# A change to a kernel

A Trainium2 kernel in raw Bass. Each change is traced through the code before it is run; then its result is given, and at the end why.

## The inputs

From the reference program:

~~~python
kernel_name = 'mk_flamingo_gated_d1_seqx_r2_8cf811'
~~~

The reference program's inputs, by name, type and shape:

~~~text
x: float32 [2, 2048, 512]
ctx_1024: float32 [2, 77, 512]
mask_BxS_ff1: float32 [2, 2048]
mask_BxS2_ik0: int32 [2, 77]
g_xattn: float32 [1]
g_ffn: float32 [1]
L0_xattn_Ws: float32 [512, 512]
L0_xattn_W: float32 [512, 512]
L0_xattn_w: float32 [512, 1]
L0_xattn_b: float32 [1, 512]
L0_xattn_Wcw: float32 [1, 512]
L0_xattn_bcw: float32 [1]
L0_xattn_Wcb: float32 [1, 512]
L0_xattn_bcb: float32 [1]
L0_ffn_clip_x: float32 [1]
L0_ffn_clip_down: float32 [1]
L0_ffn_w_gate: float32 [1408, 512]
L0_ffn_w_up: float32 [1408, 512]
L0_ffn_w_down: float32 [512, 1408]
~~~

## The kernel

This version passes the check below. Parts that the changes do not touch are left out, as marked.

~~~python
import concourse.bass as bass
from concourse import mybir
from contextlib import ExitStack
def flamingo_gated_block(nc, x, ctx_in, q_mask, g_xattn, g_ffn, Ws, W, w, b, Wcw, bcw, Wcb, bcb,
                         clip_x, clip_down, w_gate, w_up, w_down, out, h_spill):
    f32 = mybir.dt.float32
    bf16 = mybir.dt.bfloat16
    i32 = mybir.dt.int32
    ALU = mybir.AluOpType
    ACT = mybir.ActivationFunctionType
    AX = mybir.AxisListType.X
    B, S, D = x.shape
    T = ctx_in.shape[1]
    I = w_gate.shape[0]
    P = 128
    TILES = B * S // P
    BT = S // P
    EC = D // P
    IC = I // P
    RB = B * S // 512
    BTL = 4
    SLOTS = 6
    SPILLED = RB - SLOTS
    NEG = -1e30
    PAD = -3e38
    EPS = 1e-5
    QMAX = 127.0
    MAGIC = 12582912.0
    PIECES = B * EC * T
    PER_B = EC * T
    UNIT, NSLOT = 3, 3
    RING = UNIT * NSLOT
    NUNIT = -(-PIECES // UNIT)
    EARLY = 2 * UNIT
    KG = -(-T // 32)
# ... lines 36 to 41 left out
    with stack:
        def sb(name, shape, dt=f32):
            return stack.enter_context(nc.sbuf_tensor(name, shape, dt))
        def sem(name):
            return stack.enter_context(nc.semaphore(name))
# ... lines 47 to 64 left out
        FIT = EC * I // D
        def x_first(i):
            return early[:, i * D:(i + 1) * D] if i < FIT else late[:, (i - FIT) * D:(i - FIT + 1) * D]
        aux = sb("aux", [P, 7680])
        w_sb = aux[:, 0:2048].rearrange("p (k e) -> p k e", k=EC)
        xs = aux[:, 2048:4096].rearrange("p (s c) -> p s c", s=4)
        wstage = aux[:, 4096:4096 + I]
        wq_sb = aux[:, 5504:5504 + I // 2].bitcast(bf16)
        txtT = aux[:, 4096:4096 + EC * B * T].rearrange("p (k n) -> p k n", k=EC)
        wcb_bc = aux[:, 4736:4736 + 2 * EC * P].rearrange("p (c k m) -> p c k m", c=2, k=EC)
        prod = aux[:, 6272:6272 + 2 * Q4 * KG * 32].rearrange("p (c t n) -> p c t n", c=2, t=Q4)
        sd_bc = aux[:, 4096:4608].rearrange("p (k c) -> p k c", k=EC)
# ... lines 77 to 84 left out
        ident = sb("ident", [P, P])
        identb = sb("identb", [P, P], bf16)
        bcast = sb("bcast", [P, P])
        atxt = sb("atxt", [P, EC, B * T])
        crow = sb("crow", [P, 2, B, KG * 32])
        wslide = sb("wslide", [P, EC, 63])
        rows16 = sb("rows16", [4 * EC, P])
# ... lines 92 to 102 left out
        rstd = sb("rstd", [P, TILES])
        ta = sb("ta", [P, TILES])
        tb = sb("tb", [P, TILES])
        mxn = sb("mxn", [P, TILES])
        mstd = sb("mstd", [P, TILES])
        smx = sb("smx", [P, Q4, Q4])
        block_sums = sb("block_sums", [P, 3, Q4])
        soft = sb("soft", [P, 3, TILES])
        num, den = soft[:, 0:2, :], soft[:, 2, :]
        gate_ws = sb("gate_ws", [P, 2, TILES])
        resA = sb("resA", [P, TILES])
        resB = sb("resB", [P, TILES])
        alpha = sb("alpha", [P, TILES])
        beta = sb("beta", [P, TILES])
        gmax = sb("gmax", [P, 4])
        wsc = sb("wsc", [P, 4])
        sgu = sb("sgu", [P, IC, 2])
        sgux = sb("sgux", [P, IC, 2])
        sd = sb("sd", [P, EC])
        hm = sb("hm", [P, RB * IC])
        ps = stack.enter_context(nc.psum_tensor("ps", [P, 8 * 512], f32))
        def bank(k):
            return ps[:, k * 512:(k + 1) * 512]
        def bankb(k):
            return bank(k).bitcast(bf16)
        TB, FB, WB, AB, SOFTB = (3, 4), (5, 6), (7, 4), (2, 0, 1, 7), (3, 4, 5, 6)
        y_ready = sem("y_ready")
        out_stored = [sem(f"out_stored{k}") for k in range(3)]
        x_in = [sem(f"x_in{k}") for k in range(BT // 2)]
        xs_in = [sem(f"xs_in{k}") for k in range(4)]
        w_in = [sem(f"w_in{k}") for k in range(2)]
        ws_in = [sem(f"ws_in{k}") for k in range(2)]
        text_in = sem("text_in")
        wq_ready = sem("wq_ready")
        wt_in = sem("wt_in")
        alpha_ready = sem("alpha_ready")
        xu_ready = sem("xu_ready")
        xt_in = [sem(f"xt_in{k}") for k in range(3)]
        h_ready = sem("h_ready")
        h_stored = [sem(f"h_stored{k}") for k in range(SPILLED)]
        x1_ready = sem("x1_ready")
        hq_low = sem("hq_low")
        hq_ready = sem("hq_ready")
        h_loaded = [sem(f"h_loaded{k}") for k in range(SPILLED)]
        cols_in = sem("cols_in")
        cols_transposed = sem("cols_transposed")
        cols_ready = sem("cols_ready")
        pool_step = sem("pool_step")
        consts_ready = sem("consts_ready")
        wslide_ready = sem("wslide_ready")
        scal_in = sem("scal_in")
        mask_in = sem("mask_in")
# ... lines 155 to 158 left out
        projected = sem("projected")
        xnT_ready = sem("xnT_ready")
        feat_ready = sem("feat_ready")
        max_ready = sem("max_ready")
# ... lines 163 to 179 left out
        xn_ready = sem("xn_ready")
        wc_spread = sem("wc_spread")
        txt_transposed = sem("txt_transposed")
        txt_copied = sem("txt_copied")
        txt_projected = sem("txt_projected")
        atxt_ready = sem("atxt_ready")
        crow_projected = sem("crow_projected")
        crow_ready = sem("crow_ready")
        rho_copied = sem("rho_copied")
        rho_transposed = sem("rho_transposed")
        smx_ready = sem("smx_ready")
        soft_step = sem("soft_step")
        wt_step = sem("wt_step")
        wq_transposed = sem("wq_transposed")
        wq_copied = sem("wq_copied")
        mstd_step = sem("mstd_step")
        sd_spread = sem("sd_spread")
        max_spread = sem("max_spread")
        max_transposed = sem("max_transposed")
        sd_transposed = sem("sd_transposed")
        scol_ready = sem("scol_ready")
        down_done = sem("down_done")
        block = stack.enter_context(nc.Block())
        order2 = list(range(SPILLED, RB)) + list(range(SPILLED))
        slot2 = [rb % SLOTS for rb in range(SPILLED, RB)] + [SPILLED % SLOTS + k for k in range(SPILLED)]
        cuts = ((0, 3), (3, 6), (6, 9), (9, IC))
        NC = len(cuts)
        LAG = RING + 1
        MAX0_AT = {8 + 2 * i: i for i in range(BT)}
        STATS_AT = {84 + 4 * i: i for i in range(BT)}
        CHAIN_AT = 150
        NORM_AT = {172 + 7 * i: i for i in range(BT)}
        MAX1_AT = {at + 2: i for at, i in NORM_AT.items()}
        COPY_AT = {at + LAG: i for at, i in NORM_AT.items()}
        FEAT_AT = {}
        for ph in range(1, B * EC):
            first = (ph - 1) * T
            turns = {3: (2, 4, 14, 16), 4: (14, 16, 30, 58)}.get(ph, (24, 26, 38, 40))
            for part in range(Q4):
                FEAT_AT[first + turns[part]] = (ph, part)
        FEAT_COPY_AT = {at + LAG: f for at, f in FEAT_AT.items()}
        JOBS = [("gu", i) for i in range(IC)] + [("d", i) for i in range(EC)]
        NJOB = len(JOBS)
        QUANT_AT = dict(zip((50, 64, 80, 96, 112, 128, 200, 220, 262, 365, 378, 400, 445, 475, 522), range(NJOB)))
        WT_AT = {at + 1: j for at, j in QUANT_AT.items()}
        WCOPY_AT = {at + 1 + LAG: j for at, j in QUANT_AT.items()}
        WT_BYTES = [16 if kind == "d" else 32 for kind, _ in JOBS]
        RHO_AT = PER_B + RING
        SHIFT_AT = {PER_B + 14 + UNIT * c: c for c in range(Q4)}
        EXP_AFTER = {at // UNIT + 2: c for at, c in SHIFT_AT.items()}
        SUMS_AT = {at + 24: c for at, c in SHIFT_AT.items()}
        MSTD_AT, SD_AT = 530, 545
        def store_out(sp, n):
            rb, j = order2[n // 4], n % 4
            sp.wait_ge(y_ready, n + 1)
            sp.dma_start(out_rows[(4 * rb + j) * P:(4 * rb + j + 1) * P, :], y[:, n % 3, :])\
              .then_inc(out_stored[n % 3], 16)
        @block.sync
        def _(sp):
            def x_pair(g):
                for i in (2 * g, 2 * g + 1):
                    sp.dma_start(x_first(i), x_rows[i * P:(i + 1) * P, :]).then_inc(x_in[g], 16)
            def text_weights(part, cols):
                sp.dma_start(ws_sb[:, :, cols], Ws.rearrange("(k p) e -> p k e", p=P)[:, :, cols]).then_inc(ws_in[part], 16)
            def feat_weights(part, cols):
                sp.dma_start(w_sb[:, :, cols], W.rearrange("(k p) e -> p k e", p=P)[:, :, cols]).then_inc(w_in[part], 16)
            sp.dma_start(rows16[0:EC, :], w.rearrange("(k p) o -> k (p o)", p=P)).then_inc(cols_in, 16)
            for c, src in enumerate((b, Wcw, Wcb)):
                sp.dma_start(rows16[EC * (c + 1):EC * (c + 2), :], src.rearrange("o (k p) -> (o k) p", p=P))\
                  .then_inc(cols_in, 16)
            sp.dma_start(txt, ctx_in.rearrange("b t d -> t b d")).then_inc(text_in, 16)
            x_pair(0)
            x_pair(1)
            text_weights(0, slice(0, P))
            feat_weights(0, slice(0, P))
            for g in range(2, BT // 2):
                x_pair(g)
            text_weights(1, slice(P, D))
            feat_weights(1, slice(P, D))
            def x_again(n):
                i = n % BT
                sp.dma_start(xs[:, i % 4, :], x_rows[(BT + i) * P:(BT + i + 1) * P, :]).then_inc(xs_in[i % 4], 16)
            def weight_in(job):
                kind, row = JOBS[job]
                if kind == "d":
                    sp.dma_start(wstage[:, :], w_down[row * P:(row + 1) * P, :]).then_inc(wt_in, 16)
                else:
                    sp.dma_start(wstage[:, 0:D], w_gate[row * P:(row + 1) * P, :]).then_inc(wt_in, 16)
                    sp.dma_start(wstage[:, D:2 * D], w_up[row * P:(row + 1) * P, :]).then_inc(wt_in, 16)
            for n in range(4):
                x_again(n)
            sp.wait_ge(crow_projected, 1)
            weight_in(0)
            for p in range(PIECES):
                if p in STATS_AT:
                    i = STATS_AT[p]
                    sp.wait_ge(stats_ready, BT + i + 1)
                    x_again(i + 4)
                if p in MAX1_AT and MAX1_AT[p] + 4 < BT:
                    i = MAX1_AT[p]
                    sp.wait_ge(max_ready, i + 1)
                    sp.wait_ge(xn_transposed, BT + i + 1)
                    x_again(i + 4)
                if p in QUANT_AT and QUANT_AT[p] + 1 < NJOB:
                    sp.wait_ge(wq_ready, QUANT_AT[p] + 1)
                    weight_in(QUANT_AT[p] + 1)
            sp.wait_ge(max_ready, BT)
            sp.wait_ge(xn_transposed, TILES)
            for n in range(TILES):
                if n >= 3:
                    sp.wait_ge(xu_ready, n - 2)
                sp.dma_start(xt[:, n % 3, :], x_rows[n * P:(n + 1) * P, :]).then_inc(xt_in[n % 3], 16)
                r, c = n // 4 - 2, n % 4
                if 0 <= r < SPILLED:
                    sp.wait_ge(h_ready, IC * (r + 1))
                    cut = slice(*cuts[c])
                    sp.dma_start(h_spill[r][:, cut, :], h_slots[:, r, cut, :]).then_inc(h_stored[r], 16)
            for n in range(TILES):
                q, j = n // 4, n % 4
                rb = order2[q]
                m = TILES + n
                sp.wait_ge(x1_ready, n - 2) if n >= 3 else sp.wait_ge(xu_ready, TILES - 2 + n)
                sp.dma_start(xt[:, m % 3, :], x_rows[(4 * rb + j) * P:(4 * rb + j + 1) * P, :])\
                  .then_inc(xt_in[m % 3], 16)
# ... lines 304 to 317 left out
        def _(pool):
# ... lines 319 to 323 left out
            pool.wait_ge(pool_step, 3)
            nc.gpsimd.tensor_copy(identb[:, :], ident[:, :]).then_inc(consts_ready, 1)
            nc.gpsimd.memset(crow[:, :, :, :], 0.0).then_inc(consts_ready, 1)
            pool.wait_ge(cols_ready, 1)
            nc.gpsimd.tensor_copy(wslide[:, :, 31:32], wcol.unsqueeze(2)).then_inc(wslide_ready, 1)
            for c, src in enumerate((g_xattn, g_ffn, clip_x, clip_down, bcw, bcb)):
                pool.dma_start(scal[:, c:c + 1], src.partition_broadcast(P)).then_inc(scal_in, 16)
            for part in range(Q4):
                for k in range(KG):
                    n = min(32, T - 32 * k)
                    pool.dma_start(maski[32 * part:32 * part + n, k, :], q_mask[:, 32 * k:32 * k + n].rearrange("b g -> g b"),
                                   allow_slow_non_contiguous=True).then_inc(mask_in, 16)
        @block.scalar
        def _(act):
            def copy_first(i):
                act.wait_ge(xn_transposed, i + 1)
                nc.scalar.activation(xnT[:, :, i * P:(i + 1) * P], bank(TB[i % 2]).rearrange("p (k c) -> p k c", k=EC),
                                     ACT.Identity).then_inc(xnT_ready, 1)
            def copy_feat_first(part):
                act.wait_ge(projected, part + 1)
                nc.scalar.activation(feat[:, 0, part * 512:(part + 1) * 512], bank(FB[part % 2]), ACT.Identity)\
                  .then_inc(feat_ready, 1)
            def early_tanh(part):
                act.wait_ge(feat_ready, part + 1)
                act.wait_ge(atxt_ready, 1)
                cols = slice(part * 512, (part + 1) * 512)
                for t in range(EARLY):
                    last = nc.scalar.activation(ring[:, t, cols], feat[:, 0, cols], ACT.Tanh, bias=atxt[:, 0, t:t + 1])
                    if part == Q4 - 1 and t % UNIT == UNIT - 1:
                        last.then_inc(tanh_done, 1)
# ... lines 354 to 365 left out
            def exp_scores(bt, c):
                act.wait_ge(shifted, Q4 * bt + c + 1)
                nc.scalar.activation(e_sb[:, c, :], e_sb[:, c, :], ACT.Exp).then_inc(exp_done, 1)
            for u in range(EARLY // UNIT, NUNIT):
                n = min(UNIT, PIECES - u * UNIT)
                at = UNIT * (u % NSLOT)
                act.wait_ge(sums_ready, u * UNIT + n - EARLY)
                nc.scalar.activation(ring[:, at:at + n, :], ring[:, at:at + n, :], ACT.Tanh).then_inc(tanh_done, 1)
                if u in EXP_AFTER:
                    exp_scores(0, EXP_AFTER[u])
# ... lines 376 to 384 left out
            def scale_x(n):
                act.wait_ge(xt_in[n % 3], 16 * (n // 3 + 1))
                if n >= 2:
                    act.wait_ge(xq_ready, n - 1)
                nc.scalar.activation(xu[:, n % 2, :], xt[:, n % 3, :], ACT.Identity, bias=beta[:, n:n + 1],
                                     scale=alpha[:, n:n + 1]).then_inc(xu_ready, 1)
            def copy_xqT(n):
                rb, j = n // 4, n % 4
                act.wait_ge(xq_transposed, n + 1)
                if rb >= 2 and j == 0:
                    act.wait_ge(up_done, IC * (rb - 1))
                nc.scalar.activation(xqT[:, rb % 2, :, j * P:(j + 1) * P],
                                     bankb(6 + n % 2)[:, 0:D].rearrange("p (k c) -> p k c", k=EC),
                                     ACT.Identity).then_inc(xqT_ready, 1)
# ... lines 399 to 416 left out
            def scale_h(q, j):
                if q >= SLOTS and j == 0:
                    act.wait_ge(h_loaded[q - SLOTS], 16 * NC)
                part = h_slots[:, slot2[q], :, j * P:(j + 1) * P]
                nc.scalar.activation(part, part, ACT.Copy, scale=gmax[:, 3:4], bias=MAGIC).then_inc(hu_ready, 1)
            def residual(n):
                m = TILES + n
                rb, j = order2[n // 4], n % 4
                g = 4 * rb + j
                act.wait_ge(xt_in[m % 3], 16 * (m // 3 + 1))
                if n >= 4:
                    act.wait_ge(y_ready, n - 3)
                nc.scalar.activation(x1[:, n % 4, :], xt[:, m % 3, :], ACT.Identity, bias=resB[:, g:g + 1],
                                     scale=resA[:, g:g + 1]).then_inc(x1_ready, 1)
# ... lines 431 to 438 left out
        def _(dve):
            steps = [0]
            def link(ins):
                steps[0] += 1
                ins.then_inc(dve_step, 1)
                dve.wait_ge(dve_step, steps[0])
            v = nc.vector
            def move(dst, src):
                return v.tensor_scalar(dst, src, 1.0, None, ALU.mult)
            def chained(lead, ops):
                for k, op in enumerate(ops):
                    if k:
                        dve.wait_ge(dve_chain, lead + k)
                    ins = op()
                    ins.then_inc(dve_chain, 1)
            def rsqrt_ops(o, a, tmp):
                ops = [lambda: v.tensor_scalar(tmp.bitcast(i32), a.bitcast(i32), 1, None, ALU.logical_shift_right),
                       lambda: v.tensor_scalar(o.bitcast(i32), tmp.bitcast(i32), -1.0, float(0x5f3759df),
                                               ALU.mult, ALU.add)]
                for _ in range(3):
                    ops += [lambda: v.tensor_tensor(tmp, o, o, ALU.mult),
                            lambda: v.scalar_tensor_tensor(tmp, tmp, -0.5, a, ALU.mult, ALU.mult),
                            lambda: v.scalar_tensor_tensor(o, tmp, 1.5, o, ALU.add, ALU.mult)]
                return ops
            def mean_rstd_ops(s):
                st, mn, vr, rs, a, c = bn[:, s, :], mean[:, s], var[:, s], rstd[:, s], ta[:, s], tb[:, s]
                return [lambda: v.tensor_tensor(mn, st[:, :, 1], st[:, :, 4], ALU.add),
                        lambda: v.tensor_scalar(mn, mn, 0.5, None, ALU.mult),
                        lambda: v.tensor_tensor(a, st[:, :, 1], st[:, :, 4], ALU.subtract),
                        lambda: v.scalar_tensor_tensor(a, a, 0.25, a, ALU.mult, ALU.mult),
                        lambda: v.tensor_tensor(c, st[:, :, 2], st[:, :, 5], ALU.add),
                        lambda: v.scalar_tensor_tensor(vr, c, 1.0 / D, a, ALU.mult, ALU.add),
                        lambda: v.tensor_scalar(c, vr, EPS, None, ALU.add)] + rsqrt_ops(rs, c, a)
            STAT = 7 + 2 + 3 * 3
            def stats_of(src, i):
                v.bn_stats(bn[:, i, :], src).then_inc(stats_ready, 1)
            def block_stats(first, n, turn):
                dve.wait_ge(stats_ready, first + n)
                chained(STAT * turn, mean_rstd_ops(slice(first, first + n)))
            def normalise(buf, i, turn):
                dve.wait_ge(dve_chain, STAT * (turn + 1))
                v.tensor_scalar(buf, buf, mean[:, i:i + 1], rstd[:, i:i + 1], ALU.subtract, ALU.mult)\
                 .then_inc(xn_ready, 1)
            def row_max(buf, i):
                dve.wait_ge(xn_ready, i + 1)
                return v.tensor_reduce(mxn[:, i:i + 1], buf, AX, ALU.max, apply_absolute_value=True)
            v.memset(negm[:, :, :], PAD)
            dve.wait_ge(cols_transposed, 1)
            v.tensor_copy(cols16[:, :, :], bank(7)[:, 0:4 * EC].rearrange("p (c k) -> p c k", c=4))\
             .then_inc(cols_ready, 1)
            dve.wait_ge(txt_transposed, 1)
            v.tensor_copy(txtT[:, 0:2, :], bank(0)[:, 0:2 * B * T].rearrange("p (k n) -> p k n", k=2))
            v.tensor_copy(txtT[:, 2:4, :], bank(1)[:, 0:2 * B * T].rearrange("p (k n) -> p k n", k=2))\
             .then_inc(txt_copied, 1)
            def first_stats(g0, g1, turn):
                for g in range(g0, g1):
                    dve.wait_ge(x_in[g], 32)
                    for i in (2 * g, 2 * g + 1):
                        stats_of(x_first(i), i)
                block_stats(2 * g0, 2 * (g1 - g0), turn)
                for i in range(2 * g0, 2 * g1):
                    normalise(x_first(i), i, turn)
            def text_bias(e):
                dve.wait_ge(txt_projected, e + 1)
                v.tensor_scalar(atxt[:, e, :], bank(AB[e])[:, 0:B * T],
                                bcol[:, e:e + 1], None, ALU.add).then_inc(atxt_ready, 1)
            first_stats(0, 2, 0)
            first_stats(2, 4, 1)
            text_bias(0)
            first_stats(4, BT // 2, 2)
            dve.wait_ge(cols_ready, 1)
            v.tensor_copy(wcb_bc, cwcol.unsqueeze(3).to_broadcast([P, 2, EC, P])).then_inc(wc_spread, 1)
            dve.wait_ge(mask_in, 16 * Q4 * KG)
            full = T // 32
            v.tensor_scalar(negm[:, 0:full, :], maski[:, 0:full, :], -NEG, NEG, ALU.mult, ALU.add)
            for part in range(Q4):
                rows = slice(32 * part, 32 * part + T - 32 * full)
                v.tensor_scalar(negm[rows, full:KG, :], maski[rows, full:KG, :], -NEG, NEG, ALU.mult, ALU.add)
            for e in range(1, EC):
                text_bias(e)
            dve.wait_ge(crow_projected, 1)
            dve.wait_ge(consts_ready, 2)
            v.tensor_copy(crow[:, :, :, 0:T], bank(TB[0])[:, 0:2 * B * T].rearrange("p (c b t) -> p c b t", c=2, b=B))\
             .then_inc(crow_ready, 1)
            def add_text(p):
                ph, t = p // T, p % T
                bt, e = ph // EC, ph % EC
                if p >= RING:
                    dve.wait_ge(scored, p - RING + 1)
                v.tensor_scalar(ring[:, p % RING, :], feat[:, ph % 2, :], atxt[:, e, bt * T + t:bt * T + t + 1], None,
                                ALU.add).then_inc(sums_ready, 1)
            def copy_xnT(i):
                dve.wait_ge(xn_transposed, BT + i + 1)
                dve.wait_ge(projected, Q4 * EC)
                v.tensor_copy(xnT[:, :, i * P:(i + 1) * P], bank(TB[i % 2]).rearrange("p (k c) -> p k c", k=EC))\
                 .then_inc(xnT_ready, 1)
            def copy_feat(ph, part):
                n = Q4 * ph + part
                dve.wait_ge(projected, n + 1)
                move(feat[:, ph % 2, part * 512:(part + 1) * 512], bank(FB[n % 2])).then_inc(feat_ready, 1)
            def soft_rho(bt):
                dve.wait_ge(scored, PER_B * (bt + 1))
                for k in range(KG):
                    v.tensor_scalar(rho_sb[:, k, :], bank(k), negm[:, k, bt:bt + 1], None, ALU.add).then_inc(rho_copied, 1)
            def by_tile(t):
                return t.rearrange("p (k r g) -> p r k g", k=KG, r=Q4)
            def soft_shift(bt, c):
                n = Q4 * bt + c
                dve.wait_ge(rho_transposed, n + 1)
                scores = by_tile(bank(SOFTB[c])[:, 0:KG * P])
                v.tensor_reduce(smx[:, c, :], scores, mybir.AxisListType.XY, ALU.max).then_inc(smx_ready, 1)
                dve.wait_ge(smx_ready, n + 1)
                v.tensor_tensor(e_sb[:, c, :].rearrange("p (r k g) -> p r k g", r=Q4, k=KG), scores,
                                smx[:, c, :].unsqueeze(2).unsqueeze(3).to_broadcast([P, Q4, KG, 32]),
                                ALU.subtract).then_inc(shifted, 1)
            def soft_sums(bt, c):
                n = Q4 * bt + c
                dve.wait_ge(exp_done, n + 1)
                e3 = e_sb[:, c, :].rearrange("p (r t) -> p r t", r=Q4)
                cr = crow[:, :, bt, :]
                v.tensor_tensor(prod, e3.unsqueeze(1).to_broadcast([P, 2, Q4, KG * 32]),
                                cr.unsqueeze(2).to_broadcast([P, 2, Q4, KG * 32]), ALU.mult).then_inc(soft_step, 1)
# ... lines 561 to 565 left out
                dve.wait_ge(soft_step, 3 * n + 2)
                tiles = soft[:, :, BT * bt:BT * (bt + 1)].rearrange("p n (r c) -> p n r c", c=Q4)
                move(tiles[:, :, :, c], block_sums[:, :, :]).then_inc(soft_step, 1)
            def quantise_weights(job):
                kind, row = JOBS[job]
                parts, width = (1, I) if kind == "d" else (2, 2 * D)
                lead = 4 * job
                step = width // parts
                whole = wstage[:, 0:width]
                dve.wait_ge(wt_in, sum(WT_BYTES[:job + 1]))
                def scaled():
                    for c in range(parts):
                        part = wstage[:, c * step:(c + 1) * step]
                        last = v.tensor_scalar(part, part, wsc[:, 2 + c:3 + c], MAGIC, ALU.mult, ALU.add)
                    return last
                for k, op in enumerate((
                        lambda: v.tensor_reduce(wsc[:, 0:parts], whole.rearrange("p (c d) -> p c d", c=parts), AX,
                                                ALU.max, apply_absolute_value=True),
                        lambda: v.tensor_scalar(wsc[:, 0:parts], wsc[:, 0:parts], 1.0 / QMAX, None, ALU.mult),
                        lambda: v.reciprocal(wsc[:, 2:2 + parts], wsc[:, 0:parts]),
                        scaled)):
                    if k:
                        dve.wait_ge(wt_step, lead + k)
                    op().then_inc(wt_step, 1)
                dve.wait_ge(wt_step, lead + 4)
                if job:
                    dve.wait_ge(wq_transposed, job)
                v.tensor_scalar(wq_sb[:, 0:width], whole, MAGIC, QMAX, ALU.subtract, ALU.min).then_inc(wq_ready, 1)
                if kind == "d":
                    move(sd[:, row:row + 1], wsc[:, 0:1])
                else:
                    move(sgu[:, row, :], wsc[:, 0:2])
            def copy_weights(job):
                kind, row = JOBS[job]
                cols = slice(row * P, (row + 1) * P)
                dve.wait_ge(wq_transposed, job + 1)
                if kind == "d":
                    move(wd[:, 0:8, cols], bankb(WB[0]).rearrange("p (j c) -> p j c", j=8))
                    move(wd[:, 8:IC, cols], bankb(WB[1])[:, 0:(IC - 8) * P]
                         .rearrange("p (j c) -> p j c", j=IC - 8)).then_inc(wq_copied, 1)
                else:
                    move(wgu8[:, :, cols], bankb(WB[0]).rearrange("p (j c) -> p j c", j=2 * EC)).then_inc(wq_copied, 1)
            for p in range(EARLY, PIECES):
                if p in MAX0_AT:
                    i = MAX0_AT[p]
                    row_max(x_first(i), i)
                if p in STATS_AT:
                    i = STATS_AT[p]
                    dve.wait_ge(xs_in[i % 4], 16 * (i // 4 + 1))
                    stats_of(xs[:, i % 4, :], BT + i)
                if p == CHAIN_AT:
                    block_stats(BT, BT, 3)
                if p in COPY_AT:
                    copy_xnT(COPY_AT[p])
                if p in NORM_AT:
                    i = NORM_AT[p]
                    dve.wait_ge(xs_in[i % 4], 16 * (BT // 4 + i // 4 + 1))
                    normalise(xs[:, i % 4, :], BT + i, 3)
                if p in MAX1_AT:
                    i = MAX1_AT[p]
                    row_max(xs[:, i % 4, :], BT + i).then_inc(max_ready, 1)
                if p in FEAT_COPY_AT:
                    ph, part = FEAT_COPY_AT[p]
                    copy_feat(ph, part)
                if p in WCOPY_AT:
                    copy_weights(WCOPY_AT[p])
                if p in QUANT_AT:
                    quantise_weights(QUANT_AT[p])
                if p == RHO_AT:
                    soft_rho(0)
                if p in SHIFT_AT:
                    soft_shift(0, SHIFT_AT[p])
                if p in SUMS_AT:
                    soft_sums(0, SUMS_AT[p])
                if p == MSTD_AT:
                    v.tensor_scalar(mstd[:, :], var[:, :], EPS, None, ALU.add).then_inc(mstd_step, 1)
                    dve.wait_ge(mstd_step, 1)
                    v.tensor_tensor(mstd[:, :], mstd[:, :], rstd[:, :], ALU.mult).then_inc(mstd_step, 1)
                    dve.wait_ge(mstd_step, 2)
                    v.tensor_tensor(mstd[:, :], mstd[:, :], mxn[:, :], ALU.mult)
                    dve.wait_ge(gates_ready, 1)
                    v.tensor_scalar(sig[:, :], sig[:, :], 1.0, None, ALU.add).then_inc(mstd_step, 1)
                    dve.wait_ge(mstd_step, 3)
                    v.reciprocal(sig[:, :], sig[:, :])
                if p == SD_AT:
                    v.tensor_copy(sd_bc, sd[:, :].unsqueeze(2).to_broadcast([P, EC, P])).then_inc(sd_spread, 1)
                if p == SD_AT + LAG + 1:
                    dve.wait_ge(sd_transposed, 1)
                    v.tensor_copy(scol, bank(TB[0])).then_inc(scol_ready, 1)
                if p % T == 0:
                    dve.wait_ge(feat_ready, Q4 * (p // T + 1))
                if p == EARLY:
                    dve.wait_ge(feat_ready, Q4)
                    dve.wait_ge(atxt_ready, EC)
                add_text(p)
            soft_rho(1)
            for c in range(Q4):
                soft_shift(1, c)
            for c in range(Q4):
                soft_sums(1, c)
            dve.wait_ge(soft_step, 3 * Q4 * B)
            link(v.reciprocal(den[:, :], den[:, :]))
            v.tensor_tensor(num[:, :, :], num[:, :, :], den[:, :].unsqueeze(1).to_broadcast([P, 2, TILES]), ALU.mult)\
             .then_inc(soft_done, 1)
            dve.wait_ge(ws_ready, 1)
            link(v.tensor_tensor(ta[:, :], gate_ws[:, 0, :], rstd[:, :], ALU.mult))
            link(v.tensor_scalar(resA[:, :], ta[:, :], tg[:, 0:1], 1.0, ALU.mult, ALU.add))
            link(v.tensor_tensor(resB[:, :], resA[:, :], resA[:, :], ALU.mult))
            link(v.tensor_tensor(resB[:, :], resB[:, :], var[:, :], ALU.mult))
            link(v.tensor_scalar(resB[:, :], resB[:, :], EPS, None, ALU.add))
            for op in rsqrt_ops(alpha[:, :], resB[:, :], tb[:, :]):
                link(op())
            link(v.tensor_tensor(alpha[:, :], alpha[:, :], resA[:, :], ALU.mult))
            link(v.tensor_tensor(tb[:, :], mstd[:, :], alpha[:, :], ALU.mult))
            def scale_of(src, c, turn):
                link(v.tensor_reduce(gmax[:, 0:1], src, AX, ALU.max, apply_absolute_value=True))
                v.tensor_copy(bcast[:, :], gmax[:, 0:1].to_broadcast([P, P])).then_inc(max_spread, 1)
                dve.wait_ge(max_transposed, turn)
                link(v.tensor_reduce(gmax[:, 1:2], bank(6)[:, 0:P], AX, ALU.max))
                link(v.tensor_scalar(gmax[:, 2:3], gmax[:, 1:2], sig[:, c:c + 1], 1.0 / QMAX, ALU.mult, ALU.mult))
                link(v.reciprocal(gmax[:, 3:4], gmax[:, 2:3]))
# ... lines 687 to 690 left out
            def quantise_x(n):
                dve.wait_ge(xu_ready, n + 1)
                link(v.tensor_scalar(xu[:, n % 2, :], xu[:, n % 2, :], MAGIC, MAGIC + QMAX, ALU.add, ALU.min))
                if n >= 2:
                    dve.wait_ge(xq_transposed, n - 1)
                v.tensor_scalar(xq[:, n % 2, :], xu[:, n % 2, :], MAGIC - QMAX - 1.0, MAGIC, ALU.max, ALU.subtract)\
                 .then_inc(xq_ready, 1)
# ... lines 698 to 702 left out
            for rb in range(RB):
                for i in range(IC):
# ... lines 705 to 714 left out
                    v.tensor_reduce(hm[:, m:m + 1], h_slots[:, rb % SLOTS, i, :], AX, ALU.max,
                                    apply_absolute_value=True).then_inc(dve_step, 1)
                    steps[0] += 1
            dve.wait_ge(dve_step, steps[0])
# ... lines 719 to 721 left out
            def clip_low(q, j):
                rows = slice(j * P, (j + 1) * P)
                dve.wait_ge(hu_ready, 4 * q + j + 1)
                if q >= 2:
                    dve.wait_ge(down_done, 4 * (q - 2) + j + 1)
                v.tensor_scalar(hq[:, q % 2, :, rows], h_slots[:, slot2[q], :, rows], MAGIC - QMAX - 1.0, MAGIC,
                                ALU.max, ALU.subtract).then_inc(hq_low, 1)
            def clip_high(q, j):
                rows = slice(j * P, (j + 1) * P)
                dve.wait_ge(hq_low, 4 * q + j + 1)
                v.tensor_scalar(hq[:, q % 2, :, rows], hq[:, q % 2, :, rows], QMAX, None, ALU.min)\
                 .then_inc(hq_ready, 1)
            for j in range(4):
# ... lines 735 to 749 left out
                    v.tensor_tensor(y[:, n % 3, :], y[:, n % 3, :], x1[:, n % 4, :], ALU.add).then_inc(y_ready, 1)
        @block.tensor
        def _(pe):
            mm = nc.tensor.matmul
            def transpose_rows(buf, i):
                pe.wait_ge(xn_ready, i + 1)
                if i >= 2:
                    pe.wait_ge(xnT_ready, i - 1)
                for k in range(EC):
                    last = nc.tensor.transpose(bank(TB[i % 2])[:, k * P:(k + 1) * P], buf[:, k * P:(k + 1) * P], ident[:, :])
                last.then_inc(xn_transposed, 1)
            def project(ph, part):
                n, e = Q4 * ph + part, ph % EC
                pe.wait_ge(xnT_ready, BT * (ph // EC) + 4 * (part + 1))
                if n >= 2:
                    pe.wait_ge(feat_ready, n - 1)
                for k in range(EC):
                    last = mm(bank(FB[n % 2]), w_sb[:, k, e * P:(e + 1) * P], xnT[:, k, part * 512:(part + 1) * 512],
                              start=(k == 0), stop=(k == EC - 1))
                last.then_inc(projected, 1)
            def project_text(e):
                for k in range(EC):
                    last = mm(bank(AB[e])[:, 0:B * T], ws_sb[:, k, e * P:(e + 1) * P],
                              txtT[:, k, :], start=(k == 0), stop=(k == EC - 1))
                last.then_inc(txt_projected, 1)
            pe.wait_ge(consts_ready, 1)
            pe.wait_ge(cols_in, 64)
            nc.tensor.transpose(bank(7)[:, 0:4 * EC], rows16[:, :], ident[0:4 * EC, 0:4 * EC])\
              .then_inc(cols_transposed, 1)
            pe.wait_ge(text_in, 16)
            for k in range(EC):
                for bt in range(B):
                    col = (k % 2) * B * T + bt * T
                    last = nc.tensor.transpose(bank(k // 2)[:, col:col + T], txt[:, bt, k * P:(k + 1) * P],
                                               ident[0:T, 0:T])
            last.then_inc(txt_transposed, 1)
            for i in range(4):
                transpose_rows(x_first(i), i)
            pe.wait_ge(w_in[0], 16)
            project(0, 0)
            pe.wait_ge(txt_copied, 1)
            pe.wait_ge(ws_in[0], 16)
            project_text(0)
            for part in range(1, Q4):
                for i in range(4 * part, 4 * part + 4):
                    transpose_rows(x_first(i), i)
                project(0, part)
            pe.wait_ge(atxt_ready, 1)
            pe.wait_ge(ws_in[1], 16)
            for e in range(1, EC):
                project_text(e)
            pe.wait_ge(wc_spread, 1)
            pe.wait_ge(xnT_ready, BT)
            for c in range(2):
                for k in range(EC):
                    last = mm(bank(TB[0])[:, c * B * T:(c + 1) * B * T], wcb_bc[:, c, k, :], txtT[:, k, :],
                              start=(k == 0), stop=(k == EC - 1))
            last.then_inc(crow_projected, 1)
            pe.wait_ge(wslide_ready, 1)
            pe.wait_ge(atxt_ready, EC)
            pe.wait_ge(w_in[1], 16)
            def score(p):
                e, t = p // T % EC, p % T
                k, g = t // 32, t % 32
                if p % UNIT == 0:
                    pe.wait_ge(tanh_done, p // UNIT + 1)
                for part in range(Q4):
                    last = mm(bank(k)[32 * part:32 * part + 32, :], wslide[:, e, 31 - g:63 - g],
                              ring[:, p % RING, part * 512:(part + 1) * 512], start=(e == 0 and g == 0), stop=True,
                              skip_group_check=True)
                last.then_inc(scored, 1)
            def transpose_scores(bt, c):
                for k in range(KG):
                    last = nc.tensor.transpose(bank(SOFTB[c])[:, k * P:(k + 1) * P], rho_sb[:, k, c * P:(c + 1) * P],
                                               ident[:, :])
                last.then_inc(rho_transposed, 1)
            def transpose_weights(job):
                kind, _ = JOBS[job]
                pe.wait_ge(wq_ready, job + 1)
                if job:
                    pe.wait_ge(wq_copied, job)
                if kind == "d":
                    chunks = [(c // 8, (c % 8) * P, c * P) for c in range(IC)]
                else:
                    chunks = [(0, (2 * k + g) * P, g * D + k * P) for k in range(EC) for g in range(2)]
                for bk, col, src in chunks:
                    last = nc.tensor.transpose(bankb(WB[bk])[:, col:col + P], wq_sb[:, src:src + P], identb[:, :])
                last.then_inc(wq_transposed, 1)
            for p in range(PIECES):
                if p in NORM_AT:
                    if NORM_AT[p] == 0:
                        pe.wait_ge(crow_ready, 1)
                    transpose_rows(xs[:, NORM_AT[p] % 4, :], BT + NORM_AT[p])
                if p in FEAT_AT:
                    ph, part = FEAT_AT[p]
                    if ph == EC + 1 and part == 0:
                        pe.wait_ge(shifted, Q4)
                    project(ph, part)
                if p in WT_AT:
                    transpose_weights(WT_AT[p])
                if p == SD_AT + 1:
                    pe.wait_ge(sd_spread, 1)
                    for j in range(EC):
                        last = nc.tensor.transpose(bank(TB[0])[:, j * P:(j + 1) * P], sd_bc[:, j, :], ident[:, :])
                    last.then_inc(sd_transposed, 1)
                if p == PER_B:
                    pe.wait_ge(rho_copied, KG)
                if PER_B < p <= PER_B + Q4:
                    transpose_scores(0, p - PER_B - 1)
                score(p)
            pe.wait_ge(scol_ready, 1)
            pe.wait_ge(wq_copied, NJOB)
            pe.wait_ge(feat_ready, Q4 * B * EC)
            pe.wait_ge(rho_copied, 2 * KG)
            for c in range(Q4):
                transpose_scores(1, c)
            pe.wait_ge(max_spread, 1)
            nc.tensor.transpose(bank(6)[:, 0:P], bcast[:, :], ident[:, :]).then_inc(max_transposed, 1)
            FIRST_STEPS = 3
            def transpose_xq(n):
                pe.wait_ge(xq_ready, n + 1)
                if n >= 2:
                    pe.wait_ge(xqT_ready, n - 1)
                for k in range(EC):
                    last = nc.tensor.transpose(bankb(6 + n % 2)[:, k * P:(k + 1) * P],
                                               xq[:, n % 2, k * P:(k + 1) * P], identb[:, :])
                last.then_inc(xq_transposed, 1)
            pe.wait_ge(alpha_ready, 1)
            pe.wait_ge(wq_copied, IC + EC)
            def first_rows(t):
                pe.wait_ge(xqT_ready, t + 1)
                cols = slice(t * P, (t + 1) * P)
                for i in range(FIRST_STEPS):
                    for g in range(2):
                        for k in range(EC):
                            last = mm(bank(3 * g + i)[:, cols], wgu8[:, 2 * k + g, i * P:(i + 1) * P],
                                      xqT[:, 0, k, cols], start=(k == 0), stop=(k == EC - 1))
                        if t == BTL - 1:
                            last.then_inc(up_done if g else gate_done, 1)
            pe.wait_ge(scol_ready, 1)
            transpose_xq(0)
# ... lines 891 to 894 left out
            for rb in range(RB):
                pe.wait_ge(xqT_ready, 4 * (rb + 1))
                for i in range(FIRST_STEPS if rb == 0 else 0, IC):
                    m = rb * IC + i
                    for g in range(2):
                        if m >= 3:
                            pe.wait_ge(silu_done if g == 0 else h_ready, m - 2)
                        for k in range(EC):
                            last = mm(bank(3 * g + m % 3), wgu8[:, 2 * k + g, i * P:(i + 1) * P],
                                      xqT[:, rb % 2, k, :], start=(k == 0), stop=(k == EC - 1))
                        last.then_inc(up_done if g else gate_done, 1)
                    turns = (4, 5, 7, 9) if rb == 0 else (2, 4, 6, 8)
                    if rb + 1 < RB and i in turns:
                        transpose_xq(4 * (rb + 1) + turns.index(i))
# ... lines 909 to 911 left out
            for q in range(RB):
                for j in range(4):
# ... lines 914 to 917 left out
                    for i in range(IC):
                        last = mm(bank(n % 6), hq[:, q % 2, i, j * P:(j + 1) * P], wd[:, i, :],
                                  start=(i == 0), stop=(i == IC - 1))
                    last.then_inc(down_done, 1)
_INS = ['x', 'ctx_1024', 'mask_BxS2_ik0', 'g_xattn', 'g_ffn', 'L0_xattn_Ws', 'L0_xattn_W', 'L0_xattn_w',
        'L0_xattn_b', 'L0_xattn_Wcw', 'L0_xattn_bcw', 'L0_xattn_Wcb', 'L0_xattn_bcb', 'L0_ffn_clip_x',
        'L0_ffn_clip_down', 'L0_ffn_w_gate', 'L0_ffn_w_up', 'L0_ffn_w_down']
def kernel(**inputs):
# ... lines 926 to 931 left out
    for name in _INS:
        a = _np.ascontiguousarray(inputs[name])
        arrays[f"in_{name}_dram"] = a
        args.append(nc.dram_tensor(f"in_{name}_dram", a.shape, _mybir.dt.from_np(a.dtype), kind="ExternalInput").ap())
    shape = arrays["in_x_dram"].shape
    out = nc.dram_tensor("out_0_dram", shape, _mybir.dt.float32, kind="ExternalOutput").ap()
    ffn = arrays["in_L0_ffn_w_gate_dram"].shape[0]
    spill = nc.dram_tensor("hidden_spill", (2, 128, ffn // 128, 512), _mybir.dt.float32, kind="Internal").ap()
# ... lines 940 to 943 left out
~~~

## The check

Each version is built for the chip and then run in the instruction-level simulator with its race detector on. The run must end, and the outputs must be finite and agree with the reference within bounds. A version can fail by a data race, a semaphore race, a deadlock, NaN or inf, wrong values, a read of memory that it has not written, or a refusal by the build. The simulator fills memory that was never written with NaN and refuses most reads of bytes that still belong to an earlier tile. The race detector takes semaphore waits and drains, with what follows from them, as order. Queue order serves between TensorE's matmuls and transposes, except in the row-tile case below; on another engine it does not order a compute instruction's write after an earlier compute instruction's read, whatever the distance. It also counts as data races, when nothing orders them, two engines on one PSUM bank and 32-partition quadrant, reads included; two matmuls from different row tiles of one tiling mode into one bank and quadrant; and two Pool instructions in which different Q7 cores both read or both write the same 16 partitions, the cores being counted from each operand's start partition. A wait on an engine's compute instruction covers its earlier compute instructions. Most reads of SBUF or PSUM bytes last written under another tensor's name are refused, padding included.

## Change 1, to the kernel above

~~~diff
--- before.py
+++ after.py
@@ -125,7 +125,7 @@
             return ps[:, k * 512:(k + 1) * 512]
         def bankb(k):
             return bank(k).bitcast(bf16)
-        TB, FB, WB, AB, SOFTB = (3, 4), (5, 6), (7, 4), (2, 0, 1, 7), (3, 4, 5, 6)
+        TB, FB, WB, AB, SOFTB = (3, 4), (5, 6), (7, 4), (2, 7, 7, 7), (3, 4, 5, 6)
         y_ready = sem("y_ready")
         out_stored = [sem(f"out_stored{k}") for k in range(3)]
         x_in = [sem(f"x_in{k}") for k in range(BT // 2)]
@@ -205,7 +205,10 @@
         cuts = ((0, 3), (3, 6), (6, 9), (9, IC))
         NC = len(cuts)
         LAG = RING + 1
-        MAX0_AT = {8 + 2 * i: i for i in range(BT)}
+        MAX0_AT = {12 + 2 * i: i for i in range(BT)}
+        TEXT_AT = {2 + 12 * (e - 1): e for e in range(1, EC)}
+        BIAS_AT = {at + LAG: e for at, e in TEXT_AT.items()}
+        CROW_AT = 8
         STATS_AT = {84 + 4 * i: i for i in range(BT)}
         CHAIN_AT = 150
         NORM_AT = {172 + 7 * i: i for i in range(BT)}
@@ -269,6 +272,7 @@
             for n in range(4):
                 x_again(n)
             sp.wait_ge(crow_projected, 1)
+            sp.wait_ge(txt_projected, EC)
             weight_in(0)
             for p in range(PIECES):
                 if p in STATS_AT:
@@ -486,10 +490,6 @@
             dve.wait_ge(cols_transposed, 1)
             v.tensor_copy(cols16[:, :, :], bank(7)[:, 0:4 * EC].rearrange("p (c k) -> p c k", c=4))\
              .then_inc(cols_ready, 1)
-            dve.wait_ge(txt_transposed, 1)
-            v.tensor_copy(txtT[:, 0:2, :], bank(0)[:, 0:2 * B * T].rearrange("p (k n) -> p k n", k=2))
-            v.tensor_copy(txtT[:, 2:4, :], bank(1)[:, 0:2 * B * T].rearrange("p (k n) -> p k n", k=2))\
-             .then_inc(txt_copied, 1)
             def first_stats(g0, g1, turn):
                 for g in range(g0, g1):
                     dve.wait_ge(x_in[g], 32)
@@ -503,6 +503,10 @@
                 v.tensor_scalar(atxt[:, e, :], bank(AB[e])[:, 0:B * T],
                                 bcol[:, e:e + 1], None, ALU.add).then_inc(atxt_ready, 1)
             first_stats(0, 2, 0)
+            dve.wait_ge(txt_transposed, 1)
+            v.tensor_copy(txtT[:, 0:2, :], bank(0)[:, 0:2 * B * T].rearrange("p (k n) -> p k n", k=2))
+            v.tensor_copy(txtT[:, 2:4, :], bank(1)[:, 0:2 * B * T].rearrange("p (k n) -> p k n", k=2))\
+             .then_inc(txt_copied, 1)
             first_stats(2, 4, 1)
             text_bias(0)
             first_stats(4, BT // 2, 2)
@@ -514,12 +518,7 @@
             for part in range(Q4):
                 rows = slice(32 * part, 32 * part + T - 32 * full)
                 v.tensor_scalar(negm[rows, full:KG, :], maski[rows, full:KG, :], -NEG, NEG, ALU.mult, ALU.add)
-            for e in range(1, EC):
-                text_bias(e)
-            dve.wait_ge(crow_projected, 1)
             dve.wait_ge(consts_ready, 2)
-            v.tensor_copy(crow[:, :, :, 0:T], bank(TB[0])[:, 0:2 * B * T].rearrange("p (c b t) -> p c b t", c=2, b=B))\
-             .then_inc(crow_ready, 1)
             def add_text(p):
                 ph, t = p // T, p % T
                 bt, e = ph // EC, ph % EC
@@ -606,6 +605,12 @@
                 else:
                     move(wgu8[:, :, cols], bankb(WB[0]).rearrange("p (j c) -> p j c", j=2 * EC)).then_inc(wq_copied, 1)
             for p in range(EARLY, PIECES):
+                if p in BIAS_AT:
+                    text_bias(BIAS_AT[p])
+                if p == CROW_AT + LAG:
+                    dve.wait_ge(crow_projected, 1)
+                    v.tensor_copy(crow[:, :, :, 0:T], bank(TB[0])[:, 0:2 * B * T].rearrange("p (c b t) -> p c b t", c=2, b=B))\
+                     .then_inc(crow_ready, 1)
                 if p in MAX0_AT:
                     i = MAX0_AT[p]
                     row_max(x_first(i), i)
@@ -654,9 +659,10 @@
                     v.tensor_copy(scol, bank(TB[0])).then_inc(scol_ready, 1)
                 if p % T == 0:
                     dve.wait_ge(feat_ready, Q4 * (p // T + 1))
+                    dve.wait_ge(atxt_ready, min(p // T, EC - 1) + 1)
                 if p == EARLY:
                     dve.wait_ge(feat_ready, Q4)
-                    dve.wait_ge(atxt_ready, EC)
+                    dve.wait_ge(atxt_ready, 1)
                 add_text(p)
             soft_rho(1)
             for c in range(Q4):
@@ -772,6 +778,9 @@
                     last = mm(bank(AB[e])[:, 0:B * T], ws_sb[:, k, e * P:(e + 1) * P],
                               txtT[:, k, :], start=(k == 0), stop=(k == EC - 1))
                 last.then_inc(txt_projected, 1)
+            def keep_warm(n):
+                for _ in range(n):
+                    mm(bank(WB[0])[:, 0:P], identb[:, :], identb[:, :], start=True, stop=True)
             pe.wait_ge(consts_ready, 1)
             pe.wait_ge(cols_in, 64)
             nc.tensor.transpose(bank(7)[:, 0:4 * EC], rows16[:, :], ident[0:4 * EC, 0:4 * EC])\
@@ -783,31 +792,24 @@
                     last = nc.tensor.transpose(bank(k // 2)[:, col:col + T], txt[:, bt, k * P:(k + 1) * P],
                                                ident[0:T, 0:T])
             last.then_inc(txt_transposed, 1)
+            pe.wait_ge(cols_ready, 1)
+            keep_warm(60)
             for i in range(4):
                 transpose_rows(x_first(i), i)
-            pe.wait_ge(w_in[0], 16)
-            project(0, 0)
             pe.wait_ge(txt_copied, 1)
             pe.wait_ge(ws_in[0], 16)
             project_text(0)
+            pe.wait_ge(w_in[0], 16)
+            project(0, 0)
+            keep_warm(24)
             for part in range(1, Q4):
                 for i in range(4 * part, 4 * part + 4):
                     transpose_rows(x_first(i), i)
                 project(0, part)
+                if part == 1:
+                    keep_warm(16)
+            pe.wait_ge(wslide_ready, 1)
             pe.wait_ge(atxt_ready, 1)
-            pe.wait_ge(ws_in[1], 16)
-            for e in range(1, EC):
-                project_text(e)
-            pe.wait_ge(wc_spread, 1)
-            pe.wait_ge(xnT_ready, BT)
-            for c in range(2):
-                for k in range(EC):
-                    last = mm(bank(TB[0])[:, c * B * T:(c + 1) * B * T], wcb_bc[:, c, k, :], txtT[:, k, :],
-                              start=(k == 0), stop=(k == EC - 1))
-            last.then_inc(crow_projected, 1)
-            pe.wait_ge(wslide_ready, 1)
-            pe.wait_ge(atxt_ready, EC)
-            pe.wait_ge(w_in[1], 16)
             def score(p):
                 e, t = p // T % EC, p % T
                 k, g = t // 32, t % 32
@@ -828,6 +830,8 @@
                 pe.wait_ge(wq_ready, job + 1)
                 if job:
                     pe.wait_ge(wq_copied, job)
+                else:
+                    pe.wait_ge(atxt_ready, EC)
                 if kind == "d":
                     chunks = [(c // 8, (c % 8) * P, c * P) for c in range(IC)]
                 else:
@@ -836,9 +840,22 @@
                     last = nc.tensor.transpose(bankb(WB[bk])[:, col:col + P], wq_sb[:, src:src + P], identb[:, :])
                 last.then_inc(wq_transposed, 1)
             for p in range(PIECES):
+                if p in TEXT_AT:
+                    pe.wait_ge(ws_in[1], 16)
+                    pe.wait_ge(atxt_ready, TEXT_AT[p])
+                    project_text(TEXT_AT[p])
+                if p == CROW_AT:
+                    pe.wait_ge(wc_spread, 1)
+                    pe.wait_ge(xnT_ready, BT)
+                    for c in range(2):
+                        for k in range(EC):
+                            last = mm(bank(TB[0])[:, c * B * T:(c + 1) * B * T], wcb_bc[:, c, k, :], txtT[:, k, :],
+                                      start=(k == 0), stop=(k == EC - 1))
+                    last.then_inc(crow_projected, 1)
                 if p in NORM_AT:
                     if NORM_AT[p] == 0:
                         pe.wait_ge(crow_ready, 1)
+                        pe.wait_ge(w_in[1], 16)
                     transpose_rows(xs[:, NORM_AT[p] % 4, :], BT + NORM_AT[p])
                 if p in FEAT_AT:
                     ph, part = FEAT_AT[p]
~~~

### Trace

1. The hunks in order.
 - `AB` goes from (2, 0, 1, 7) to (2, 7, 7, 7), so text projections 1 to 3 use PSUM bank 7.
 - `MAX0_AT` shifts to 12..42. New tables are `TEXT_AT` = {2:1, 14:2, 26:3}, `BIAS_AT` = {12:1, 24:2, 36:3} (LAG = 10) and `CROW_AT` = 8.
 - SP: an extra wait `txt_projected` EC stands before `weight_in(0)`, which writes `wstage` over `txtT`.
 - DVE: the `txtT` copies (banks 0, 1) move after `first_stats(0, 2, 0)`.
 - DVE: `text_bias(1..3)` and the `crow` copy move into the piece loop, and the `atxt_ready` waits change.
 - PE: `keep_warm` is added on bank 7. `project_text(0)` goes before `project(0, 0)`, and the waits before the score loop are removed or moved.
 - PE: `transpose_weights` job 0 waits `atxt_ready` EC. `project_text(1..3)` and the crow matmuls go into the piece loop. The `w_in[1]` wait goes under `NORM_AT[p] == 0`.

2. Bank 7 at the start. The transpose of `rows16` writes bank 7 columns 0:16, and DVE reads them into `cols16` with `cols_ready`. PE waits `cols_ready` 1 before `keep_warm(60)`. That orders the overwrite after the read, and orders the smaller row tile of the `rows16` transpose before the full-height matmuls. `keep_warm` reads `identb`, whose Pool copy raises `consts_ready`, waited at 1. Operands are bf16 from SBUF with a 128-column fp32 output in one bank, which is legal.

3. Bank 7 for e = 1, 2, 3. At p = 2 PE waits `atxt_ready` 1 and runs `project_text(1)`; earlier writers there are only PE. DVE reads it at p = 12 after `txt_projected` 2. At p = 14 PE waits `atxt_ready` 2 before overwriting, and at p = 26 it waits 3. Is job 0's transpose at p = 51 ordered after `text_bias(3)`? `pe.wait_ge(atxt_ready, EC)` in the new else branch closes that.

4. Can the interleaving deadlock? DVE at p = 12 has passed `add_text(11)`, which needs `scored` 3. It then needs `txt_projected` 2, which PE issues ahead of `score(2)`. PE at p = 14 needs the bias of DVE's turn 12; unit 4, needed by `score(12)`, already requires `add_text(14)`, so DVE is past it. At p = 26 PE has passed `score(24)`, which needs `add_text(26)`, beyond bias turn 24. DVE turn 36 needs `txt_projected` 4, issued ahead of `score(26)`, and `add_text(35)` needed `scored` 27. No cycle appears.

5. Start-up order. PE transposes rows 0..3 after `xn_ready`, which comes from `first_stats(0, 2, 0)`. DVE next waits `txt_transposed`, issued by PE beforehand, and raises `txt_copied`. PE waits for that before `project_text(0)`. The same wait puts DVE's reads of banks 0 and 1 ahead of `score(0)`; the wait on the second copy covers the first. Bank 2 is read by `text_bias(0)`, and `pe.wait_ge(atxt_ready, 1)` stands before scoring. These close.

6. The crow matmuls at p = 8 write bank 3 after `xnT_ready` BT, so ACT's copies from it are over, and `wc_spread` covers `wcb_bc`. DVE waits `crow_projected` at turn 18. `crow_ready` is waited before the transposes at p = 172, the next writes to bank 3.

7. `aux` reuse. `weight_in(0)` writes `wstage[:, 0:2D]`, over `txtT` and part of `wcb_bc`. Their last readers are `project_text(3)` at p = 26 and crow at p = 8, and SP waits both semaphores. DVE's write of `wq_sb` at turn 50 overlaps the tail of `wcb_bc`, but DVE waited `crow_projected` at turn 18. PE reaches p = 26 without anything SP still owes: its `STATS_AT` loop starts at 84. Closed.

8. `atxt` reads. `add_text` for ph 0 uses e = 0, covered by `atxt_ready` 1. At p = T the wait is min(1, 3) + 1 = 2, at 2T it is 3, at 3T it is 4. The increments come from turns 12, 24 and 36 of the same engine, all before T, since the turn table reaches 58 within a phase. Closed.

9. The removed PE waits, one by one. `ws_in[1]` is re-taken at p = 2, `wc_spread` and `xnT_ready` at p = 8, `wslide_ready` stays ahead of the scores, and `atxt_ready` EC is split. `w_in[1]` is now waited only where `NORM_AT[p] == 0`, and `NORM_AT = {172 + 7 * i: i ...}` puts that at p = 172. Who reads the bytes it guards before 172?

10. SP loads them with `feat_weights(1, slice(P, D))`: `w_sb[:, :, 128:512]`, then `w_in[1]` += 16. The reader is `project`, with `w_sb[:, k, e * P:(e + 1) * P]` and e = ph % EC. For ph = 1, `first = (ph - 1) * T` = 0 and turns default to (24, 26, 38, 40), so `FEAT_AT[24] = (1, 0)`. At p = 24 PE runs `project(1, 0)`, n = 4, e = 1, reading columns 128:256. Phase 2 reads 256:384 from p = T + 24, also before 172.

11. Does another wait order that read? `project(1, 0)` waits `xnT_ready` 4 and `feat_ready` 3. Neither ACT's copies nor DVE's depend in the printed lines on `w_in[1]`. `w_in[0]` counts only the columns 0:128 transfer. `ws_in[1]`, waited at p = 2, belongs to the previous DMA on the SP queue. The Trainium skill, "DMA: Bandwidth & Descriptors", says that only the full semaphore count means a DMA's data has landed, and that DMAs on one queue are not ordered in completion. SP's further DMAs (`x_again`, `weight_in`) do not cover it either: DVE first waits for `xs_in` at turn 84 and for `wt_in` at turn 50, so nothing that PE waits for before p = 24 follows a wait on them.

12. The DMA write of `w_sb[:, :, 128:512]` and the PE read at p = 24 thus have nothing between them. In simulated time the load has probably landed long before 24 pieces have been scored, so NaN is less likely than a race report. The ACT lines left out and the lines behind `early` and `late` are not visible; none of the verdict rests on them.

13. `MAX0_AT` now ends at turn 42, before the first weight copy at turn 61, so the `x_first` reads stay ahead of that copy in DVE's turns.

14. Weighing: the bank 7 sharing and the `txtT` reuse close by explicit waits, and no deadlock was found. The misplaced `w_in[1]` wait leaves an unordered DMA write and TensorE read on every schedule. The forecast is a data race on `w_sb` at the projection of phase 1.

Verdict before the run: it fails with a data race (chance of passing: 4 in 100).

### Result

The version failed with a data race.

~~~text
RaceCondition: Single-core race (core 0)
READ(aux) without proper synchronization with prior op WRITE(aux) that updates w_in1 to 16, but this READ only waited on w_in1 >= 0. The prior op is SDMA packets on HWDGE queue of SP (qSPDynamicHW) engines 0,1,2,3,4,5,6,7,8,9,10,11,12,13,14,15 (#24 on engine 0).
Prior Instruction I-76 :  SP DMACopy out=[dt.float32@aux_set+128:[[7680, 128], [512, 4], [1, 384]]] in=[dt.float32@in_L0_xattn_W_dram_set+128:[[512, 128], [65536, 4], [1, 384]]] queue=qSPDynamicHW mode=Copy oob_is_err=True cce_op=AluOpType.bypass single_packet=False ant_dge_precooked=True  update:S[w_in1]+=16
Current Instruction I-4941 :  PE Matmult wait:S[feat_ready]>=3 out=[dt.float32@ps_set+2560:[[4096, 128], [1, 512]]] in=[dt.float32@big_set+18432:[[33792, 128], [1, 512]], dt.float32@aux_set+128:[[7680, 128], [1, 128]]] start_tensor_calc=True stop_tensor_calc=False tile_size=(128, 128) tile_position=(0, 0) 
~~~

## Trying a fix

Steps 9 to 12 found it: w_in1 is w_in[1], the prior SP copy is the 384-column load of w_sb, and PE I-4941 with feat_ready>=3 is project(1, 0) at p = 24, reading aux column 128 while the wait stands at p = 172.

~~~diff
--- before.py
+++ after.py
@@ -856,8 +856,9 @@
                     if NORM_AT[p] == 0:
                         pe.wait_ge(crow_ready, 1)
-                        pe.wait_ge(w_in[1], 16)
                     transpose_rows(xs[:, NORM_AT[p] % 4, :], BT + NORM_AT[p])
                 if p in FEAT_AT:
                     ph, part = FEAT_AT[p]
+                    if ph == 1 and part == 0:
+                        pe.wait_ge(w_in[1], 16)
                     if ph == EC + 1 and part == 0:
                         pe.wait_ge(shifted, Q4)
~~~

The wait for the full 16 now precedes the first matmul that reads columns 128:512 of w_sb, and PE order covers every later projection. SP issues that load before any wait on scoring, so no cycle arises. The other removed PE waits recount as closed. What remains is a hidden fault after p = 24: project_text(3) now reads ws_sb at p = 26, and the late x_first reads reach turn 42, both over storage whose layout is left out. Chance of passing: 86 in 100.

The patched version passed the check.

The run confirms that the wait for 16 closes the race on `w_sb`, and that no fault hidden behind it fails the check; the patched version was not run on a chip. It cures the fault and adds no more order than needed: the load may still overlap the first 24 pieces. Nothing of the change is given up. Restoring the wait ahead of the score loop would also serve. The forecast's worry about the storage of `ws_sb` and `x_first` rested on left-out lines.

## Why change 1 failed

The rule that decides the case is in the Trainium skill, "DMA: Bandwidth & Descriptors": a reader of a DMA's data has to be ordered after a wait for the full semaphore count, and sharing a queue is no substitute for that wait. Before the change, `pe.wait_ge(w_in[1], 16)` stood ahead of the score loop and so ahead of every projection that reads these columns. A chip is exposed too: nothing holds the matmul back if the load is late, and it would then use stale weights.

The trace in hindsight. The forecast was right. Step 10 decided it, by placing the first read of columns 128:256 at p = 24; step 11 then ruled out the other waits as cover. Step 12's view that the load "has probably landed" is a guess about timing that the race report leaves open. The trace named no second fault, and the patched version passes with the bank 7 sharing and the delayed text projections that steps 3, 4 and 7 closed.

To carry over. When a wait on a DMA semaphore is moved from ahead of a loop into one branch of it, find the first iteration that reads any of the loaded bytes, and check that the branch runs before it or that another wait orders that read after the full count.
